# A change to a kernel

A Trainium2 kernel in raw Bass. Each change is traced through the code before it is run; then its result is given, and at the end why.

## The inputs

The reference program's inputs, by name, type and shape:

~~~text
x: float32 [32, 64, 512]
ctx_4096: float32 [32, 64, 512]
g_xattn: float32 [1]
g_ffn: float32 [1]
L0_xattn_Wq: float32 [4096, 512]
L0_xattn_Wk: float32 [1024, 512]
L0_xattn_Wv: float32 [1024, 512]
L0_xattn_Wd: float32 [512, 4096]
L0_ffn_qweight: int32 [512, 384]
L0_ffn_weight_scale: float32 [512, 1]
L0_ffn_weight_zero_point: float32 [512, 1]
L0_ffn_bias: float32 [512]
~~~

## The kernel

This version passes the check below. Parts that the changes do not touch are left out, as marked.

~~~python
from contextlib import ExitStack
import concourse.bass as bass
from concourse import mybir
F32 = mybir.dt.float32
F16 = mybir.dt.float16
BF16 = mybir.dt.bfloat16
I32 = mybir.dt.int32
ALU = mybir.AluOpType
ACT = mybir.ActivationFunctionType
AX = mybir.AxisListType
P = 128
B, S, D = 32, 64, 512
HEADS, GROUPS, DK = 32, 8, 128
HPG = HEADS // GROUPS
KC = D // P
TOKENS = B * S
BT = 512
BLOCKS = TOKENS // BT
TILES = BT // P
# ... lines 20 to 23 left out
HB = BT // 2
HK = D // 2
HI, LO = 0, 1
# ... lines 27 to 41 left out
NORMS = ((1, 0), (1, 1), (2, 0), (1, 2), (2, 1), (1, 3), (2, 2), (2, 3))
DVE_LO = (1, 3, 28, 29, 30, 31)
C0_DVE = (2, 3)
FFN_DVE = tuple(range(12, 16))
def build(nc, x, ctxT, wqT, wkT, wvT, wdT, g_x, g_f, qw, w_scale, w_zero, bias, out):
    with ExitStack() as stack:
# ... lines 48 to 51 left out
        def sem(name):
            return stack.enter_context(nc.semaphore(name))
# ... lines 54 to 57 left out
        kept_s = nc.dram_tensor("kept_s", [GROUPS, P, 2 * HPG * KC * DK], F16).ap()
# ... lines 59 to 61 left out
        raw_q = sb("raw_q", [P, 2, HPG, KC, DK])
        raw_kv = sb("raw_kv", [P, 4, KC, DK])
        raw_k = raw_kv[:, 0:2, :, :]
        raw_v = raw_kv[:, 2:4, :, :]
        raw_d = sb("raw_d", [P, 2, HPG, D])
# ... lines 67 to 69 left out
        wd = sb("wd", [P, 2, HPG, D], F16)
        q = sb("q", [P, 2, BPB, HALVES, HPG, HQ], F16)
# ... lines 72 to 74 left out
        sc = sb("sc", [P, HALVES, BPB, S])
        pr = sb("pr", [P, HALVES, BPB, 2, S], F16)
# ... lines 77 to 93 stand in the diff
        ff_rows = sb("ff_rows", [P, 3, D])
        ZERO_ROW, SCALE_ROW, BIAS_ROW = range(3)
        xn = sb("xn", [P, TILES, D])
        xh = sb("xh", [P, TILES, 2, D], F16)
        junk = sb("junk", [P, 2 * D], BF16)
# ... lines 99 to 104 stand in the diff
        ones = small[:, 0:1]
        odd = small[:, 1:3]
# ... lines 107 to 127 left out
        w_mul = sb("w_mul", [P, GROUPS + 1, 4])
# ... lines 129 to 136 left out
        py = [bank("py0"), bank("py1")]
# ... lines 138 to 145 left out
        def pair(name):
            return [sem(name + "0"), sem(name + "1")]
        wq_ld, wk_ld, wv_ld, wd_ld = pair("wq_ld"), pair("wk_ld"), pair("wv_ld"), pair("wd_ld")
# ... lines 149 to 155 stand in the diff
        r_mm, p1_ok, p5_ok, u2_ok = sem("r_mm"), sem("p1_ok"), sem("p5_ok"), sem("u2_ok")
        c11_ok, c12_ok, c22_ok = sem("c11_ok"), sem("c12_ok"), sem("c22_ok")
# ... lines 158 to 165 left out
        w_ss_ok, w_nm, w_exp_ok, w_mul_ok, w_pow_ok = [
            sem(s) for s in ("w_ss_ok", "w_nm", "w_exp_ok", "w_mul_ok", "w_pow_ok")]
# ... lines 168 to 171 left out
        wq_hi, wq_lo = sem("wq_hi"), sem("wq_lo")
        wk_hi, wk_lo = sem("wk_hi"), sem("wk_lo")
        wv_hi, wv_lo = sem("wv_hi"), sem("wv_lo")
        wd_hi, wd_lo = sem("wd_hi"), sem("wd_lo")
# ... lines 176 to 182 left out
        q_mm, q_hi, q_lo = sem("q_mm"), sem("q_hi"), sem("q_lo")
# ... lines 184 to 192 left out
        ffw_int, ffw_sum, ffw_ok, odd_ok = sem("ffw_int"), sem("ffw_sum"), sem("ffw_ok"), sem("odd_ok")
# ... lines 194 to 197 left out
        def wait(eng, s, count):
            if count > 0:
                eng.wait_ge(s, count)
# ... lines 201 to 212 left out
        def squares_done(s):
            return 4 + 6 * s if s < GROUPS else 4 + 6 * (GROUPS - 1) + 2
# ... lines 215 to 225 left out
        def wait_x_lo(eng, t):
            if t in DVE_LO:
                eng.wait_ge(xd_lo, DVE_LO.index(t) + 1)
# ... lines 229 to 233 left out
        LATE = tuple(range((BLOCKS - 2) * TILES, (BLOCKS - 1) * TILES))
        FINAL = len(NORMS) - 1
        BY_PE = (0, 1, FINAL)
        def tile_count(t):
            return BY_PE.index(t // TILES) * TILES + t % TILES
        def transposed(eng, call):
            if call in BY_PE:
# ... lines 241 to 247 stand in the diff
        def pair_count(m, r):
            return 2 * (m - FIRST_FAST) + r + 1
        def run_count(m, r, i):
            return len(RUN) * (m - FIRST_FAST) + RUN.index((r, i)) + 1
        def deferred(n):
            return fast(n + 2)
        def half(bank):
            return bank[:, 0:HB]
        BANK_X, BANK_Y, BANK_Z = (pa[0], av[1]), (pa[1], pa[1]), (av[0], av[0])
        def quadrant(c, r, head, tokens):
# ... lines 258 to 274 stand in the diff
            eng.wait_ge(t12_ld, 16 * 16 * blocks)
            eng.wait_ge(t3_ld, 16 * 8 * blocks)
            eng.wait_ge(t4_ld, 16 * 8 * blocks)
        def ffn_of(n):
            g, tb = n % GROUPS, n // GROUPS
            if g == 3 and 0 < tb < BLOCKS - 1:
# ... lines 281 to 286 left out
        def _(sp):
            def load_qkv(g):
                par = g % 2
                if g >= 2:
                    sp.wait_ge(wq_hi, 4 * (g - 1))
                    sp.wait_ge(wq_lo, 4 * (g - 1))
                sp.dma_start(raw_q[:, par, :, :, :],
                             wqT[g].rearrange("p (h k n) -> p h k n", h=HPG, k=KC)).then_inc(wq_ld[par], 16)
                if g >= 2:
                    sp.wait_ge(wk_hi, g - 1)
                    sp.wait_ge(wk_lo, g - 1)
                sp.dma_start(raw_k[:, par, :, :], wkT[g].rearrange("p (k n) -> p k n", k=KC)).then_inc(wk_ld[par], 16)
                if g >= 2:
                    sp.wait_ge(wv_hi, g - 1)
                    sp.wait_ge(wv_lo, g - 1)
# ... lines 302 to 339 left out
            def back_d_last():
                sp.wait_ge(q_mm, 4 * (STEPS - 1))
# ... lines 342 to 349 left out
            def load_block(tb):
                wait(sp, stored, 16 * TILES * (tb - 2))
# ... lines 352 to 357 left out
            def transpose_norm(call, some):
                which, tb = NORMS[call]
                if which == 1:
                    wait(sp, q_mm, 4 * GROUPS * (tb - 1))
                    wait(sp, f_mm, TILES * (tb - 1))
                else:
                    sp.wait_ge(q_mm, 4 * GROUPS * (tb + 1))
                for t, c, i in some:
                    sp.wait_ge(x_hi, TILES * call + t + 1)
                    wait_x_lo(sp, TILES * call + t)
# ... lines 368 to 380 stand in the diff
                g, tb = n % GROUPS, n // GROUPS
                few = 4 if fast(n + 1) else 8
                if tb > 0 and g in (1, 2):
                    call = NORMS.index((2, tb - 1))
                    transpose_norm(call, transposes(call)[16 * (g - 1):16 * (g - 1) + few])
                if 0 < tb < BLOCKS - 1:
# ... lines 387 to 394 stand in the diff
                if tb > 0 and g in (1, 2):
                    call = NORMS.index((2, tb - 1))
# ... lines 397 to 427 stand in the diff
                        sp.dma_start(ff_raw[j::4, i, :], qw[word, rows, :]).then_inc(ff_ld, 16)
# ... lines 429 to 431 left out
            def store(t):
                if t in FFN_DVE:
                    sp.wait_ge(out_dve, FFN_DVE.index(t) + 1)
# ... lines 435 to 439 left out
            for half in range(2):
                sp.dma_start(raw_q[:, 0, 2 * half:2 * half + 2, :, :].rearrange("p h k n -> p (h k n)"),
                             wqT[0][:, half * 2 * D:(half + 1) * 2 * D]).then_inc(wq0_ld[half], 16)
# ... lines 443 to 453 left out
            for n in range(STEPS):
# ... lines 455 to 463 left out
                if g == 1 and tb + 1 < BLOCKS:
# ... lines 465 to 467 left out
                if tb == 0:
                    keep_d(g)
                    if g + 2 < GROUPS:
# ... lines 471 to 477 stand in the diff
                    back_d(n)
                transpose_rest(n)
                if m < STEPS:
                    duplicate_v(m)
# ... lines 482 to 493 stand in the diff
        @block.gpsimd
        def _(pool):
# ... lines 496 to 513 left out
            def weight_lo(out, raw, hi, scale, done):
                nonlocal scaled
                scaled += 1
                pool.tensor_scalar(raw, raw, scale, None, ALU.mult).then_inc(w_scaled, 1)
                pool.wait_ge(w_scaled, scaled)
                pool.tensor_tensor(out, raw, hi, ALU.subtract).then_inc(done, 1)
            def split_wd(g, h):
                pool.wait_ge(wd_hi, 4 * g + h + 1)
                weight_lo(wd[:, LO, h, :], raw_d[:, g % 2, h, :], wd[:, HI, h, :], w_mul[:, g + 1, 3:4], wd_lo)
            def split_wk(g):
                pool.wait_ge(wk_hi, g + 1)
                pool.wait_ge(wk_lo, g)
                weight_lo(wk[:, g % 2, LO, :, :], raw_k[:, g % 2, :, :], wk[:, g % 2, HI, :, :], w_mul[:, g, 1:2], wk_lo)
            def split_wv(g):
                pool.wait_ge(wv_hi, g + 1)
                pool.wait_ge(wv_lo, g)
# ... lines 530 to 534 left out
            def ln_rstd(call):
# ... lines 536 to 542 left out
                for i in range(3):
                    y = rs[:, i, :]
                    chained(pool.tensor_tensor(rs_t[:, :], y, y, ALU.mult))
                    chained(pool.tensor_tensor(rs_t[:, :], rs_t[:, :], half_var[:, :], ALU.mult))
                    chained(pool.tensor_scalar(rs_t[:, :], rs_t[:, :], 1.5, 1.0 if i < 2 else XN_SCALE,
# ... lines 548 to 555 stand in the diff
                pool.tensor_tensor(a21, a11, a21, ALU.subtract).then_inc(s_mix, 1)
                pool.wait_ge(s_mix, 4 * g + 2)
                pool.tensor_tensor(a11, a22, a11, ALU.subtract).then_inc(s_mix, 1)
# ... lines 559 to 565 stand in the diff
                wait_x_lo(pool, TILES * (call + 1) - 1)
                b11, b21 = xn[:, 0:2, 0:HK], xn[:, 0:2, HK:D]
                b12, b22 = xn[:, 2:4, 0:HK], xn[:, 2:4, HK:D]
                pool.tensor_tensor(b12, b12, b11, ALU.subtract).then_inc(t_mix, 1)
                pool.wait_ge(t_mix, done + 1)
                pool.tensor_tensor(b22, b22, b12, ALU.subtract).then_inc(t_mix, 1)
                pool.wait_ge(t_mix, done + 2)
# ... lines 573 to 579 stand in the diff
                    pool.wait_ge(row_ok, 3)
                pool.wait_ge(xn_ok, TILES * NORMS.index((2, t // TILES)) + t % TILES + 1)
                pool.tensor_tensor(acc(t), acc(t), ff_rows[:, BIAS_ROW, :], ALU.add).then_inc(xb_ok, 1)
            def ffn_add(t):
# ... lines 584 to 586 left out
                pool.tensor_tensor(acc(t), acc(t), part, ALU.add).then_inc(out_pool, 1)
            pool.wait_ge(const_ok, 1 + HPG)
# ... lines 589 to 591 left out
            for n in range(STEPS):
                g, tb = n % GROUPS, n // GROUPS
                call = norm_of(n)
# ... lines 595 to 602 stand in the diff
                        mixed_lo(mix_of(n), t)
                if call is not None:
                    ln_rstd(call)
                if ffn_of(n) is not None and fast(n + 1):
# ... lines 607 to 632 left out
        def _(act):
# ... lines 634 to 715 left out
            def ln_hi(t, summed):
# ... lines 717 to 723 left out
                at = NORMS[call][1] * TILES + t % TILES
                act.activation(xh[:, t % TILES, HI, :], xn[:, t % TILES, :], ACT.Copy,
                               accum_out=x_sum[:, at:at + 1] if summed else None).then_inc(x_hi, 1)
            def ln_out(t):
                act.wait_ge(xT_mm, tile_count(t) + 1)
                par = NORMS[t // TILES][1] % 2
                at = t % TILES * P
# ... lines 731 to 738 left out
            def p_transposed(n, p):
                act.wait_ge(pT_mm, 2 * n + p + 1)
                act.copy(pT[:, :, :, p * HQ:(p + 1) * HQ],
                         pp[:, :].bitcast(F16).rearrange("p (b h s) -> p b h s", b=BPB, h=HPG)).then_inc(pT_ok, 1)
            def av_part(n, j):
                act.wait_ge(av_mm, 4 * n + j + 1)
                for bb in range(2):
                    at = (2 * j + bb) * S
# ... lines 747 to 750 left out
            def copy_p1(m, r):
                act.wait_ge(r_mm, run_count(m, r, 1))
                wait(act, quad_lo, 3 * (pair_count(m, r) - 3) + 1)
                act.copy(p1[:, r, :], half(BANK_X[r])).then_inc(p1_ok, 1)
            def copy_p5(m, r):
                act.wait_ge(r_mm, run_count(m, r, 5))
                wait(act, quad_lo, 3 * (pair_count(m, r) - 2) + 2)
                act.copy(p5, half(BANK_Y[r])).then_inc(p5_ok, 1)
            def copy_u2(m, r):
                act.wait_ge(r_mm, run_count(m, r, 6))
                wait(act, quad_lo, 3 * (pair_count(m, r) - 1))
# ... lines 762 to 765 left out
            def hi_11(m, r):
                quad_hi(c11_ok, pair_count(m, r), r, 0, 0, p1[:, r, :]).then_inc(quad_hi_ok, 1)
            def hi_22(m, r):
                quad_hi(c22_ok, pair_count(m, r), r, 1, 1, p5).then_inc(quad_hi_ok, 1)
            def hi_12(m, r):
# ... lines 771 to 798 stand in the diff
            squares_q(0, 0)
# ... lines 800 to 819 left out
            for n in range(STEPS):
# ... lines 821 to 831 left out
                if fast(m):
# ... lines 833 to 843 left out
                    p_part(n, 1)
# ... lines 845 to 852 stand in the diff
                    hi_21(m, 1)
# ... lines 854 to 858 left out
                    if g in (5, 6) and tb + 1 < BLOCKS:
# ... lines 860 to 900 left out
                av_part(n, 0)
# ... lines 902 to 909 stand in the diff
                    squares_d(2, 0)
                    squares_d(2, 1)
                if g in (5, 6) and tb + 1 < BLOCKS:
                    split_ctx(tb + 1, (0, 1) if g == 5 else (2, 3))
                av_part(n, 2)
                if prep:
                    for h in range(HPG):
# ... lines 917 to 942 left out
        def _(dve):
# ... lines 944 to 959 left out
            def weight_scale(s, cols):
                powers_of_two(pp[:, cols], w_exp[:, cols], w_pow[:, s, cols], w_mul[:, s, cols],
                              w_nm, w_exp_ok, w_mul_ok, w_pow_ok, scale_count(s, cols.start))
# ... lines 963 to 975 left out
            def block_factors(tb):
# ... lines 977 to 983 left out
                at = slice(tb * GROUPS, (tb + 1) * GROUPS)
# ... lines 985 to 989 left out
            def lo_part(out, in0, scale, hi, done):
                dve.scalar_tensor_tensor(out=out, in0=in0, scalar=scale, in1=hi,
                                         op0=ALU.mult, op1=ALU.subtract).then_inc(done, 1)
# ... lines 993 to 1010 left out
            def add_11(m, r):
                dve.wait_ge(r_mm, run_count(m, r, 2))
                dve.wait_ge(p1_ok, pair_count(m, r))
                dve.tensor_tensor(p1[:, r, :], half(BANK_Z[r]), p1[:, r, :], ALU.add).then_inc(c11_ok, 1)
            def add_22(m, r):
                dve.wait_ge(r_mm, run_count(m, r, 7))
                dve.wait_ge(p5_ok, pair_count(m, r))
                dve.tensor_tensor(p5, half(BANK_X[r]), p5, ALU.add).then_inc(c22_ok, 1)
            def add_12(m, r):
                dve.wait_ge(r_mm, run_count(m, r, 3))
                dve.wait_ge(u2_ok, pair_count(m, r))
                dve.tensor_tensor(u2, half(BANK_Y[r]), u2, ALU.add).then_inc(c12_ok, 1)
            def quad_low(m, r, at, head, tokens, part):
                dve.wait_ge(quad_hi_ok, 3 * pair_count(m, r) - 3 + at)
# ... lines 1025 to 1033 left out
                quad_low(m, r, 3, 0, 1, u2)
            def lo_21(m, r):
# ... lines 1036 to 1046 stand in the diff
            def v_part(m):
                dve.wait_ge(v_hi, m + 1)
                lo_part(v_nat[:, :, LO, :], pa[1][:, :].rearrange("p (t n) -> p t n", t=TILES), K_SCALE,
                        v_nat[:, :, HI, :], v_lo)
            def scores(n, p):
                dve.wait_ge(s_mm, 2 * n + p + 1)
                dve.scalar_tensor_tensor(out=sc[:, p, :, 0:keys(p)], in0=(pp, ps)[p][:, 0:BPB * keys(p)].rearrange("p (b s) -> p b s", b=BPB),
                                         scalar=f_score[:, n:n + 1], in1=mask[:, :, S - keys(p):S].to_broadcast([P, BPB, keys(p)]),
                                         op0=ALU.mult, op1=ALU.add).then_inc(s_masked, 1)
# ... lines 1056 to 1061 left out
            def normalise(n, p):
                dve.wait_ge(exp_ok, 2 * n + p + 1)
                dve.tensor_reduce(row_sum[:, p, :], sc[:, p, :, 0:keys(p)], AX.X, ALU.add).then_inc(sum_ok, 1)
# ... lines 1065 to 1067 left out
                dve.scalar_tensor_tensor(out=sc[:, p, :, 0:keys(p)], in0=sc[:, p, :, 0:keys(p)], scalar=P_SCALE,
                                         in1=row_inv[:, p, :].unsqueeze(2).to_broadcast([P, BPB, keys(p)]),
                                         op0=ALU.mult, op1=ALU.mult).then_inc(norm_ok, 1)
# ... lines 1071 to 1074 left out
            def av_part(n, j):
                dve.wait_ge(av_hi, 4 * n + j + 1)
                for bb in range(2):
                    at = (2 * j + bb) * S
                    last = dve.scalar_tensor_tensor(
# ... lines 1080 to 1110 left out
            def ln_stats_of(call, pair):
                before = 4 * call + 2 * pair
                two = slice(pair, pair + 2)
# ... lines 1114 to 1118 left out
                dve.tensor_scalar(half_var[:, two], mv[:, two, 1], LN_EPS, -0.5, ALU.add, ALU.mult).then_inc(seed_ok, 1)
# ... lines 1120 to 1123 left out
                dve.tensor_scalar(rs[:, 0, two].bitcast(I32), rs_bits[:, two], -1.0, float(RSQRT_MAGIC),
                                  ALU.mult, ALU.add).then_inc(seed_ok, 1)
                dve.wait_ge(seed_ok, before + 4)
            def rstd_here(before, at):
# ... lines 1128 to 1133 left out
                for i in range(3):
# ... lines 1135 to 1137 left out
                    if i < 2:
                        chained(dve.scalar_tensor_tensor(out=rs[:, i + 1, at], in0=rs_u[:, at], scalar=1.5, in1=y,
                                                         op0=ALU.add, op1=ALU.mult))
                chained(dve.tensor_scalar(rs_u[:, at], rs_u[:, at], 1.5, XN_SCALE, ALU.add, ALU.mult))
                chained(dve.tensor_tensor(rstd[:, at], rs_u[:, at], rs[:, 2, at], ALU.mult))
            def ln_norm(t):
                call, at = t // TILES, t % TILES
                which, tb = NORMS[call]
                if 0 < call < len(NORMS) - 1:
# ... lines 1147 to 1154 stand in the diff
                dve.wait_ge(x_hi, t + 1)
                dve.wait_ge(xn_ok, t + 1)
                dve.tensor_tensor(xh[:, t % TILES, LO, :], xn[:, t % TILES, :], xh[:, t % TILES, HI, :],
                                  ALU.subtract).then_inc(xd_lo, 1)
            def second_rows():
                dve.tensor_reduce(odd[:, 0:1], ident[:, :].rearrange("p (i j) -> p j i", j=4)[:, 1, :], AX.X,
                                  ALU.add).then_inc(odd_ok, 1)
                dve.wait_ge(odd_ok, 1)
                dve.tensor_scalar(odd[:, 1:2], odd[:, 0:1], -1.0, None, ALU.mult).then_inc(odd_ok, 1)
                dve.wait_ge(odd_ok, 2)
# ... lines 1165 to 1182 stand in the diff
                dve.tensor_scalar(ff_rows[:, BIAS_ROW, :], ff_rows[:, BIAS_ROW, :], tg[:, 1:2], None,
                                  ALU.mult).then_inc(row_ok, 1)
                dve.wait_ge(row_ok, 1)
                dve.scalar_tensor_tensor(out=ff_rows[:, ZERO_ROW, :], in0=ff_rows[:, ZERO_ROW, :], scalar=-1.0,
                                         in1=ff_rows[:, SCALE_ROW, :], op0=ALU.mult, op1=ALU.mult).then_inc(row_ok, 1)
                dve.wait_ge(row_ok, 3)
            def ffn_zero(t):
                dve.wait_ge(xb_ok, t + 1)
                dve.wait_ge(x_hi, TILES * NORMS.index((2, t // TILES)) + t % TILES + 1)
                dve.scalar_tensor_tensor(out=acc(t), in0=ff_rows[:, ZERO_ROW, :], scalar=x_sum[:, t:t + 1],
                                         in1=acc(t), op0=ALU.mult, op1=ALU.add).then_inc(xr_ok, 1)
# ... lines 1194 to 1205 stand in the diff
            def ffn_result(t):
                dve.wait_ge(xr_ok, t + 1)
                dve.wait_ge(f_scaled, t + 1)
                dve.tensor_tensor(acc(t), acc(t), xn[:, t % TILES, :], ALU.add).then_inc(out_dve, 1)
# ... lines 1210 to 1238 left out
            dve.tensor_scalar(tgy[:, :], tg[:, 0:1], Y_UNSCALE, None, ALU.mult).then_inc(tgy_ok, 1)
            dve.wait_ge(tgy_ok, 1)
# ... lines 1241 to 1252 stand in the diff
                call = norm_of(n)
                ffn = ffn_of(n)
                prep = tb == 0 and g + 2 < GROUPS
                t0 = ffn * TILES if ffn is not None else 0
# ... lines 1257 to 1266 left out
                if fast(m):
# ... lines 1268 to 1287 left out
                    lo_12(m, 1)
# ... lines 1289 to 1299 stand in the diff
                    if ffn is not None:
                        ffn_scaled(t0 + 1)
                        ffn_scaled(t0 + 2)
                    if call is not None and g == 0:
# ... lines 1304 to 1339 left out
                for j in range(TILES):
# ... lines 1341 to 1362 left out
                    if g == norm_step(tb) - 1 and tb + 1 < BLOCKS:
                        if j < 2:
                            ln_bn(NORMS.index((1, tb + 1)), 2 + j)
                        elif j == 2:
                            ln_stats(NORMS.index((1, tb + 1)))
                    if n == GROUPS and j == 0:
# ... lines 1369 to 1376 stand in the diff
            scores(n, 0)
# ... lines 1378 to 1421 left out
        def _(pe):
# ... lines 1423 to 1431 left out
            def q_unit(m, h):
                g, tb = m % GROUPS, m // GROUPS
                if tb == 0:
                    pe.wait_ge(wq_hi, 4 * g + h + 1)
                    pe.wait_ge(wq_lo, 4 * g + h + 1)
                elif h == 0:
                    pe.wait_ge(q_back[m % 2], backs(m))
                if h == 0:
                    if g == 0:
                        transposed(pe, NORMS.index((1, tb)))
                    wait(pe, k_hi, m)
                    wait(pe, k_lo, m)
                elif h == 1:
                    wait(pe, v_hi, m)
                    wait(pe, v_lo, m)
# ... lines 1447 to 1449 left out
                product(pa[h % 2][:, :], lambda a, i: wq[:, m % 2, a, h, i, :], lambda b, i: xT[:, tb % 2, b, i, :],
                        KC).then_inc(q_mm, 1)
            def run(m, r, i):
                tb = m // GROUPS
# ... lines 1454 to 1464 stand in the diff
                    pe.wait_ge(k_lo, m)
                elif (r, i) == (0, 5):
                    pe.wait_ge(v_hi, m)
                    pe.wait_ge(v_lo, m)
                elif (r, i) == (0, 2):
# ... lines 1470 to 1480 left out
                elif i == 7:
                    pe.wait_ge(u2_ok, pair_count(m, r))
                elif i == 3:
                    pe.wait_ge(p5_ok, pair_count(m, r))
                elif i == 4:
# ... lines 1486 to 1496 stand in the diff
                w_half = 0 if i in (1, 6, 7) else 2
                b = xT[:, par, :, :, :] if i in (1, 2, 3) else tT[par]
                b_half = 0 if i in (1, 5, 7) else 2
                at = slice(HB, BT) if i in (3, 5, 6) else slice(0, HB)
# ... lines 1501 to 1507 left out
                if i == 4:
                    last.then_inc(q_mm, 2)
                else:
                    last.then_inc(r_mm, 1)
            def k_unit(m):
                g, tb = m % GROUPS, m // GROUPS
                if tb == 0:
                    pe.wait_ge(wk_hi, g + 1)
                    pe.wait_ge(wk_lo, g + 1)
                else:
                    pe.wait_ge(k_back[m % 2], backs(m))
                pe.wait_ge(q_hi, 4 * m + (2 if fast(m) else 3))
                pe.wait_ge(q_lo, 4 * m + (2 if fast(m) else 3))
# ... lines 1521 to 1529 left out
            def v_unit(m, tiles):
                g, tb = m % GROUPS, m // GROUPS
                if 0 in tiles:
                    if tb == 0:
                        pe.wait_ge(wv_hi, g + 1)
                        pe.wait_ge(wv_lo, g + 1)
                    else:
                        pe.wait_ge(v_back[m % 2], backs(m))
                    if fast(m):
                        pe.wait_ge(c12_ok, pair_count(m, 1))
                    else:
                        pe.wait_ge(q_hi, 4 * m + 4)
                        pe.wait_ge(q_lo, 4 * m + 4)
                for t in tiles:
                    at = slice(t * P, (t + 1) * P)
                    last = product(pa[1][:, at], lambda a, i: cT[:, tb % 2, a, i, at],
                                   lambda b, i: wv[:, m % 2, b, i, :], KC)
                if TILES - 1 in tiles:
                    last.then_inc(v_mm, 1)
# ... lines 1549 to 1617 left out
            def ln_transpose(t, av_before):
# ... lines 1619 to 1624 left out
                for c in (HI, LO):
                    for i in range(KC):
                        part = xh[:, t % TILES, c, i * P:(i + 1) * P]
                        at = (c * KC + i) * P
# ... lines 1629 to 1663 left out
            def weight_norms(first, last, ready, c_before=0):
# ... lines 1665 to 1667 left out
                done = pe.matmul(pp[:, first:last + 1], ones[:, :].to_broadcast([P, P]), w_ss[:, first:last + 1],
                                 start=True, stop=not halves)
                if halves:
                    at = slice(halves[0], halves[-1] + 1, 3)
                    more = slice(4 + halves[0] // 3, 5 + halves[-1] // 3)
                    done = pe.matmul(pp[:, at], ones[:, :].to_broadcast([P, P]), w_ss[:, more],
                                     start=False, stop=True)
                done.then_inc(w_nm, 1)
# ... lines 1676 to 1693 left out
            k_unit(0)
# ... lines 1695 to 1703 stand in the diff
                ffn = ffn_of(n)
                t0 = ffn * TILES if ffn is not None else 0
                score_unit(n, 0)
                score_unit(n, 1)
                if fast(m):
# ... lines 1709 to 1847 left out
~~~

## The check

Each version is built for the chip and then run in the instruction-level simulator with its race detector on. The run must end, and the outputs must be finite and agree with the reference within bounds. A version can fail by a data race, a semaphore race, a deadlock, NaN or inf, wrong values, a read of memory that it has not written, or a refusal by the build. The simulator fills memory that was never written with NaN and refuses most reads of bytes that still belong to an earlier tile.

## Change 1, to the kernel above

~~~diff
--- before.py
+++ after.py
@@ -77,17 +77,15 @@
         pT = sb("pT", [P, BPB, HPG, S], F16)
         att = sb("att", [P, 2, HPG, BT], F16)
         c_raw = sb("c_raw", [P, KC, BT])
-        ff_raw = raw_q[:, 0, :, :, :].rearrange("p h k n -> p h (k n)").bitcast(I32)
-        ff_int = raw_d[:, 0, :, :].bitcast(I32)
-        ff_sum = raw_d[:, 1, :, :]
         tT = [raw[:, 0, :, :, :].rearrange("p h k n -> p (h k n)").bitcast(F16).rearrange(
-            "p (c k n) -> p c k n", c=2, k=KC) for raw in (raw_q, raw_d.rearrange("p c h (k n) -> p c h k n", k=KC))]
+            "p (c k n) -> p c k n", c=2, k=KC) for raw in (raw_q, raw_q)]
         ws = [raw[:, 1, :, :, :].rearrange("p h k n -> p (h k n)").bitcast(F16).rearrange(
             "p (c h k n) -> p c h k n", c=2, h=HPG, k=KC)
             for raw in (raw_q, raw_d.rearrange("p c h (k n) -> p c h k n", k=KC))]
-        raw_s = raw_d[:, 0, :, :]
+        raw_s = [raw_d[:, 0, :, :], raw_q[:, 0, :, :, :].rearrange("p h k n -> p h (k n)")]
         th = raw_kv.rearrange("p a k n -> p (a k n)").bitcast(F16).rearrange("p (t c n) -> p t c n", t=TILES, c=2)
         xs = raw_kv.rearrange("p t k n -> p t (k n)")
+        ff_raw = raw_kv.rearrange("p t k n -> p t (k n)").bitcast(I32)
         wd_last = raw_q[:, 1, :, :, :].rearrange("p h k n -> p (h k n)").bitcast(F16).rearrange(
             "p (c h n) -> p c h n", c=2, h=HPG)
         ff_w = sb("ff_w", [P, KC, D], F16)
@@ -99,6 +97,8 @@
         u2 = junk[:, 0:D].bitcast(F32)
         p5 = junk[:, D:2 * D].bitcast(F32)
         p1 = sb("p1", [P, 2, HB])
+        ff_int = p1[:, :, :].rearrange("p r n -> p (r n)").bitcast(I32)
+        ff_sum = junk[:, :].bitcast(F32)
         ident = sb("ident", [P, P], F16)
         mask = sb("mask", [P, 1, S])
         small = sb("small", [P, 70])
@@ -149,7 +149,7 @@
         q_kept, k_kept, v_kept, d_kept = sem("q_kept"), sem("k_kept"), sem("v_kept"), sem("d_kept")
         q_back, k_back, v_back, d_back = pair("q_back"), pair("k_back"), pair("v_back"), sem("d_back")
         d_last = sem("d_last")
-        s_ld, s_kept, s_back = sem("s_ld"), sem("s_kept"), pair("s_back")
+        s_ld, s_kept, s_back = pair("s_ld"), pair("s_kept"), pair("s_back")
         s_mix, s_hi, s_lo = sem("s_mix"), sem("s_hi"), sem("s_lo")
         t_mix, t_hi, t_lo = sem("t_mix"), sem("t_hi"), sem("t_lo")
         t12_ld, t3_ld, t4_ld = sem("t12_ld"), sem("t3_ld"), sem("t4_ld")
@@ -241,7 +241,8 @@
                 eng.wait_ge(xT_ok, tile_count(TILES * (call + 1) - 1) + 1)
             else:
                 eng.wait_ge(xT_ld, 16 * sum(len(transposes(c)) for c in range(2, call + 1)))
-        FIRST_FAST = 2 * GROUPS
+        FIRST_FAST = 3 * GROUPS
+        FIRST_BLOCK = FIRST_FAST // GROUPS
         RUN = ((0, 1), (0, 5), (0, 2), (0, 6), (0, 7), (0, 3), (1, 1), (1, 5), (1, 2), (1, 6), (1, 7), (1, 3))
         def fast(m):
             return FIRST_FAST <= m < STEPS
@@ -258,17 +259,18 @@
             return q[:, c, tokens * BPB // 2:(tokens + 1) * BPB // 2, :, 2 * r + head, :]
         def by_batch(part):
             return part.rearrange("p (b u s) -> p b u s", b=BPB // 2, u=HALVES)
+        def stage_uses(g):
+            return [e for e in range(g) if STAGE[e] == STAGE[g]]
         def mixing(n):
-            if n in (FIRST_FAST - 3, FIRST_FAST - 2):
-                return n - (FIRST_FAST - 3)
-            g = n - (FIRST_FAST - 2)
-            return g if 2 <= g < GROUPS else None
+            g = n - (BLOCKS * 2 + 5)
+            return (g,) if 0 <= g < GROUPS else ()
+        STAGE = (0,) * GROUPS
         def mix_of(n):
             g, tb = n % GROUPS, n // GROUPS
-            return tb + 1 if g == 4 and 0 < tb < BLOCKS - 1 else None
+            return tb + 1 if g == 4 and FIRST_BLOCK <= tb + 1 < BLOCKS else None
         def transposes(call):
             return [(t, c, i) for t in range(TILES) for c in (HI, LO) for i in range(KC)
-                    if NORMS[call][0] == 2 or t < 2 or i >= 2]
+                    if NORMS[call][0] == 2 or NORMS[call][1] < FIRST_BLOCK or t < 2 or i >= 2]
         MIXED = ([(t, c, i) for t in (2, 3) for c in (HI, LO) for i in range(KC)]
                  + [(t, c, i) for i_half in ((0, 1), (2, 3)) for t in (0, 1) for c in (HI, LO) for i in i_half])
         def mixed_done(eng, blocks):
@@ -368,13 +370,10 @@
                     sp.dma_start(xT[:, tb % 2, c, i, t * P:(t + 1) * P], xh[:, t, c, i * P:(i + 1) * P],
                                  transpose=True).then_inc(xT_ld, 16)
             def transpose_mixed(tb, some):
-                if tb == 2:
-                    sp.wait_ge(ffw_ok, KC)
-                else:
-                    sp.wait_ge(s_lo, HPG * GROUPS)
+                sp.wait_ge(s_lo, HPG * GROUPS)
                 for t, c, i in some:
-                    sp.wait_ge(t_hi, TILES * (tb - 2) + t + 1)
-                    sp.wait_ge(t_lo, TILES * (tb - 2) + t + 1)
+                    sp.wait_ge(t_hi, TILES * (tb - FIRST_BLOCK) + t + 1)
+                    sp.wait_ge(t_lo, TILES * (tb - FIRST_BLOCK) + t + 1)
                     sp.dma_start(tT[tb % 2][:, c, i, t * P:(t + 1) * P], th[:, t, c, i * P:(i + 1) * P],
                                  transpose=True).then_inc(t12_ld if t >= 2 else t3_ld if i < 2 else t4_ld, 16)
             def transpose_first(n):
@@ -387,8 +386,8 @@
                     call = NORMS.index((1, tb + 1))
                     if g in (4, 5):
                         transpose_norm(call, transposes(call)[16 * (g - 4):16 * (g - 4) + few])
-                    elif g == 6 and tb == 1:
-                        transpose_mixed(tb + 1, MIXED[12:20])
+                    elif g == 6 and tb + 1 >= FIRST_BLOCK:
+                        transpose_mixed(tb + 1, MIXED[12:16 if fast(n + 1) else 20])
             def transpose_rest(n):
                 g, tb = n % GROUPS, n // GROUPS
                 few = 4 if fast(n + 1) else 8
@@ -397,31 +396,32 @@
                     transpose_norm(call, transposes(call)[16 * (g - 1) + few:16 * g])
                 if 0 < tb < BLOCKS - 1:
                     call = NORMS.index((1, tb + 1))
-                    if g == 4:
-                        transpose_norm(call, transposes(call)[few:16])
-                    elif g == 5:
-                        transpose_norm(call, transposes(call)[16 + few:24])
-                        if tb == 1:
-                            transpose_mixed(tb + 1, MIXED[0:12])
-                    elif g == 6:
-                        transpose_mixed(tb + 1, MIXED[20:32] if tb == 1 else MIXED[12:32])
+                    if g in (4, 5):
+                        transpose_norm(call, transposes(call)[16 * (g - 4) + few:16 * (g - 3)])
+                    if g == 5 and tb + 1 >= FIRST_BLOCK:
+                        transpose_mixed(tb + 1, MIXED[0:12])
+                    elif g == 6 and tb + 1 >= FIRST_BLOCK:
+                        transpose_mixed(tb + 1, MIXED[16 if fast(n + 1) else 20:32])
             def load_mix(g):
-                if g == 0:
-                    sp.wait_ge(ffw_ok, KC)
+                if stage_uses(g):
+                    sp.wait_ge(s_lo, HPG * (stage_uses(g)[-1] + 1))
                 else:
-                    sp.wait_ge(s_lo, HPG * g)
-                sp.dma_start(raw_s, wqT[g].rearrange("p (h n) -> p h n", h=HPG)).then_inc(s_ld, 16)
+                    sp.wait_ge(wq_lo, HPG * GROUPS)
+                    sp.wait_ge(wq_hi, HPG * GROUPS)
+                    sp.wait_ge(wd_lo, HPG * GROUPS)
+                    sp.wait_ge(wd_hi, HPG * GROUPS)
+                sp.dma_start(raw_s[STAGE[g]], wqT[g].rearrange("p (h n) -> p h n", h=HPG)).then_inc(s_ld[STAGE[g]], 16)
             def keep_mix(g):
                 sp.wait_ge(s_hi, HPG * (g + 1))
                 sp.wait_ge(s_lo, HPG * (g + 1))
-                sp.dma_start(kept_s[g], ws[g % 2].rearrange("p c h k n -> p (c h k n)")).then_inc(s_kept, 16)
+                sp.dma_start(kept_s[g], ws[g % 2].rearrange("p c h k n -> p (c h k n)")).then_inc(s_kept[g % 2], 16)
             def back_mix(m):
                 sp.wait_ge(q_mm, 4 * (m - 1))
-                sp.wait_ge(s_kept, 16 * GROUPS)
+                sp.wait_ge(s_kept[m % 2], 16 * GROUPS // 2)
                 sp.dma_start(ws[m % 2].rearrange("p c h k n -> p (c h k n)"), kept_s[m % GROUPS]).then_inc(s_back[m % 2], 16)
             def load_ffn():
-                sp.wait_ge(wq_lo, 4 * GROUPS)
-                sp.wait_ge(wq_hi, 4 * GROUPS)
+                sp.wait_ge(wk_lo, GROUPS)
+                sp.wait_ge(wv_lo, GROUPS)
                 for i in range(KC):
                     rows = slice(i * P // 4, (i + 1) * P // 4)
                     for j, word in enumerate((0, 0, 1, 2)):
@@ -471,7 +471,7 @@
                         load_d(g + 2)
                 if GROUPS <= m + 1 < STEPS:
                     back_qkv(m + 1)
-                if m + 1 >= FIRST_FAST + GROUPS and fast(m + 1):
+                if fast(m + 1):
                     back_mix(m + 1)
                 transpose_first(n)
                 if fast(m) and n < LAST:
@@ -482,12 +482,10 @@
                 if ffn_of(n) is not None:
                     for t in range(ffn_of(n) * TILES, (ffn_of(n) + 1) * TILES):
                         store(t)
-                if mixing(n) is not None:
-                    keep_mix(mixing(n))
-                if mixing(n + 1) is not None:
-                    load_mix(mixing(n + 1))
-                if g == 5 and tb == 2:
-                    transpose_mixed(tb + 1, MIXED[0:12])
+                for done in mixing(n):
+                    keep_mix(done)
+                for done in mixing(n + 1):
+                    load_mix(done)
             for t in LATE[:2] + FFN_DVE[:2] + LATE[2:] + FFN_DVE[2:]:
                 store(t)
             sp.wait_ge(stored, 16 * BLOCKS * TILES)
@@ -548,8 +546,8 @@
                                                ALU.add, ALU.mult))
                     chained(pool.tensor_tensor(rs[:, i + 1, :] if i < 2 else rstd[:, :], rs_t[:, :], y, ALU.mult))
             def mix_weights(g):
-                pool.wait_ge(s_ld, 16 * (g + 1))
-                two = raw_s.rearrange("p (r e) n -> p r e n", e=2)
+                pool.wait_ge(s_ld[STAGE[g]], 16 * (len(stage_uses(g)) + 1))
+                two = raw_s[STAGE[g]].rearrange("p (r e) n -> p r e n", e=2)
                 a11, a12 = two[:, :, 0, 0:HK], two[:, :, 0, HK:D]
                 a21, a22 = two[:, :, 1, 0:HK], two[:, :, 1, HK:D]
                 pool.tensor_tensor(a22, a22, a21, ALU.add).then_inc(s_mix, 1)
@@ -559,7 +557,7 @@
                 pool.wait_ge(s_mix, 4 * g + 3)
                 pool.tensor_tensor(a12, a12, a11, ALU.subtract).then_inc(s_mix, 1)
             def mix_norm(tb):
-                call, done = NORMS.index((1, tb)), 4 * (tb - 2)
+                call, done = NORMS.index((1, tb)), 4 * (tb - FIRST_BLOCK)
                 if fast(GROUPS * (tb - 1) + 5):
                     pool.wait_ge(q_lo, 4 * (GROUPS * (tb - 1) + 5) + 2)
                 pool.wait_ge(x_hi, TILES * (call + 1))
@@ -573,7 +571,7 @@
                 pool.tensor_tensor(b21, b21, b22, ALU.subtract).then_inc(t_mix, 1)
                 pool.tensor_tensor(b11, b22, b11, ALU.subtract).then_inc(t_mix, 1)
             def mixed_lo(tb, t):
-                pool.wait_ge(t_hi, TILES * (tb - 2) + t + 1)
+                pool.wait_ge(t_hi, TILES * (tb - FIRST_BLOCK) + t + 1)
                 pool.tensor_tensor(th[:, t, LO, :], xn[:, t, :], th[:, t, HI, :], ALU.subtract).then_inc(t_lo, 1)
             def residual(t):
                 if t == 0:
@@ -595,8 +593,8 @@
                 if n == 0:
                     split_wk(1)
                     split_wv(1)
-                if mixing(n) is not None:
-                    mix_weights(mixing(n))
+                for some in mixing(n):
+                    mix_weights(some)
                 if mix_of(n) is not None:
                     mix_norm(mix_of(n))
                     for t in range(TILES):
@@ -771,28 +769,22 @@
                 quad_hi(c12_ok, pair_count(m, r), r, 0, 1, u2).then_inc(quad_hi_ok, 1)
             def hi_21(m, r):
                 quad_hi(q_mm, 4 * m + 2 * r + 2, r, 1, 0, half(BANK_X[r])).then_inc(q_hi, 2)
-            def mix_hi(g, heads):
-                if 0 in heads:
-                    act.wait_ge(s_mix, 4 * (g + 1))
-                    if g == 0:
-                        act.wait_ge(wq_lo, HPG * GROUPS)
-                    elif g == 1:
-                        act.wait_ge(ffw_ok, KC)
-                    else:
-                        act.wait_ge(q_mm, 4 * (FIRST_FAST + g - 1))
-                        act.wait_ge(s_kept, 16 * (g - 1))
-                for h in heads:
-                    act.activation(ws[g % 2][:, HI, h, :, :], raw_s[:, h, :].rearrange("p (k n) -> p k n", k=KC),
+            def mix_hi(g):
+                act.wait_ge(s_mix, 4 * (g + 1))
+                if g < 2:
+                    act.wait_ge(wq_lo, HPG * GROUPS)
+                    act.wait_ge(wd_lo, HPG * GROUPS)
+                else:
+                    act.wait_ge(s_kept[g % 2], 16 * (g // 2))
+                for h in range(HPG):
+                    act.activation(ws[g % 2][:, HI, h, :, :], raw_s[STAGE[g]][:, h, :].rearrange("p (k n) -> p k n", k=KC),
                                    ACT.Copy, scale=w_mul[:, g, 0:1]).then_inc(s_hi, 1)
             def mixed_hi(tb, t):
                 if t == 0:
-                    act.wait_ge(t_mix, 4 * (tb - 1))
+                    act.wait_ge(t_mix, 4 * (tb - FIRST_BLOCK + 1))
                     act.wait_ge(out_pool, TILES * (tb - 1))
-                    if tb == 2:
-                        act.wait_ge(wk_lo, GROUPS)
-                        act.wait_ge(wv_lo, GROUPS)
-                    else:
-                        mixed_done(act, 1)
+                    if tb > FIRST_BLOCK:
+                        mixed_done(act, tb - FIRST_BLOCK)
                 act.activation(th[:, t, HI, :], xn[:, t, :], ACT.Copy).then_inc(t_hi, 1)
             act.wait_ge(const_0, 1)
             act.activation(primed[:, :], ones[:, :], ACT.Exp)
@@ -845,8 +837,6 @@
                     copy_p5(m, 1)
                     copy_u2(m, 1)
                     hi_11(m, 1)
-                    if mixing(n) is not None:
-                        mix_hi(mixing(n), range(HPG))
                     hi_22(m, 1)
                     hi_12(m, 1)
                     p_transposed(n, 0)
@@ -902,8 +892,8 @@
                 av_part(n, 1)
                 if ahead:
                     v_part(m)
-                if mixing(n) is not None:
-                    mix_hi(mixing(n), range(HPG))
+                for some in mixing(n):
+                    mix_hi(some)
                 if prep:
                     squares_kv(g + 2)
                 if n == 0:
@@ -1036,11 +1026,10 @@
                 dve.wait_ge(q_hi, 4 * m + 2 * r + 2)
                 dve.scalar_tensor_tensor(out=quadrant(LO, r, 1, 0), in0=by_batch(half(BANK_X[r])), scalar=Q_SCALE,
                                          in1=quadrant(HI, r, 1, 0), op0=ALU.mult, op1=ALU.subtract).then_inc(q_lo, 2)
-            def mix_lo(g, heads):
-                for h in heads:
-                    dve.wait_ge(s_hi, HPG * g + h + 1)
-                    lo_part(ws[g % 2][:, LO, h, :, :], raw_s[:, h, :].rearrange("p (k n) -> p k n", k=KC),
-                            w_mul[:, g, 0:1], ws[g % 2][:, HI, h, :, :], s_lo)
+            def mix_lo(g, h):
+                dve.wait_ge(s_hi, HPG * g + h + 1)
+                lo_part(ws[g % 2][:, LO, h, :, :], raw_s[STAGE[g]][:, h, :].rearrange("p (k n) -> p k n", k=KC),
+                        w_mul[:, g, 0:1], ws[g % 2][:, HI, h, :, :], s_lo)
             def k_part(m):
                 dve.wait_ge(k_hi, m + 1)
                 lo_part(k[:, LO, :], pa[0][:, :], K_SCALE, k[:, HI, :], k_lo)
@@ -1147,8 +1136,8 @@
                     dve.wait_ge(rs_ok, 12 * call)
                 if call > 0:
                     wait_x_lo(dve, t - TILES)
-                if call > 2 and NORMS[call - 1][0] == 1:
-                    dve.wait_ge(t_lo, TILES * (NORMS[call - 1][1] - 2) + at + 1)
+                if call > 0 and NORMS[call - 1][0] == 1 and NORMS[call - 1][1] >= FIRST_BLOCK:
+                    dve.wait_ge(t_lo, TILES * (NORMS[call - 1][1] - FIRST_BLOCK) + at + 1)
                 dve.tensor_scalar(xn[:, at, :], acc(tb * TILES + at), mv[:, at, 0:1],
                                   rstd[:, at:at + 1], ALU.subtract, ALU.mult).then_inc(xn_ok, 1)
             def ln_lo(t):
@@ -1165,18 +1154,18 @@
             def ffn_weight(i):
                 if i == 0:
                     dve.wait_ge(ff_ld, 16 * (4 * KC + 3))
-                    dve.wait_ge(wd_hi, 4 * GROUPS)
-                    dve.wait_ge(wd_lo, 4 * GROUPS)
-                dve.tensor_scalar(ff_int[:, i, :], ff_raw[:, i, :], 0, 63,
+                    dve.wait_ge(w_ss_ok, squares_done(GROUPS))
+                wait(dve, ffw_ok, i)
+                dve.tensor_scalar(ff_int, ff_raw[:, i, :], 0, 63,
                                   ALU.logical_shift_right, ALU.bitwise_and).then_inc(ffw_int, 1)
                 dve.tensor_scalar(ff_raw[:, i, :], ff_raw[:, i, :], 6, 63,
                                   ALU.logical_shift_right, ALU.bitwise_and).then_inc(ffw_int, 1)
                 dve.wait_ge(ffw_int, 2 * i + 2)
-                dve.scalar_tensor_tensor(out=ff_sum[:, i, :], in0=ff_raw[:, i, :], scalar=odd[:, 0:1],
-                                         in1=ff_int[:, i, :], op0=ALU.mult, op1=ALU.add).then_inc(ffw_sum, 1)
+                dve.scalar_tensor_tensor(out=ff_sum, in0=ff_raw[:, i, :], scalar=odd[:, 0:1],
+                                         in1=ff_int, op0=ALU.mult, op1=ALU.add).then_inc(ffw_sum, 1)
                 dve.wait_ge(ffw_sum, i + 1)
-                dve.scalar_tensor_tensor(out=ff_w[:, i, :], in0=ff_int[:, i, :], scalar=odd[:, 1:2],
-                                         in1=ff_sum[:, i, :], op0=ALU.mult, op1=ALU.add).then_inc(ffw_ok, 1)
+                dve.scalar_tensor_tensor(out=ff_w[:, i, :], in0=ff_int, scalar=odd[:, 1:2],
+                                         in1=ff_sum, op0=ALU.mult, op1=ALU.add).then_inc(ffw_ok, 1)
             def ffn_rows():
                 dve.tensor_scalar(ff_rows[:, SCALE_ROW, :], ff_rows[:, SCALE_ROW, :], tg[:, 1:2], 1.0 / XN_SCALE,
                                   ALU.mult, ALU.mult).then_inc(row_ok, 1)
@@ -1194,12 +1183,10 @@
             def ffn_scaled(t):
                 wait_x_lo(dve, TILES * NORMS.index((2, t // TILES)) + t % TILES)
                 dve.wait_ge(f_mm, t + 1)
-                if t == 0:
-                    dve.wait_ge(wk_lo, GROUPS)
-                    dve.wait_ge(wv_lo, GROUPS)
-                elif t % TILES == 0 and t not in FFN_DVE:
+                if t % TILES == 0 and t > 0 and t not in FFN_DVE:
                     dve.wait_ge(out_pool, t)
-                    mixed_done(dve, t // TILES)
+                    if t // TILES + 2 > FIRST_BLOCK:
+                        mixed_done(dve, t // TILES + 2 - FIRST_BLOCK)
                 bank, part = pa if t in LATE else py, xn if t in FFN_DVE else xs
                 dve.tensor_tensor(part[:, t % TILES, :], bank[t % 2][:, :], ff_rows[:, SCALE_ROW, :],
                                   ALU.mult).then_inc(f_scaled, 1)
@@ -1241,12 +1228,12 @@
             ctx_factors(0)
             k_part(0)
             weight_scale(1, slice(0, 1))
+            weight_scale(1, slice(1, 3))
             dve.wait_ge(w_mul_ok, 3)
             for h in range(2):
                 high(wq[:, 1, HI, h, :, :], raw_q[:, 1, h, :, :], w_mul[:, 1, 0:1], wq_hi)
                 split_wq(1, h)
             v_part(0)
-            weight_scale(1, slice(1, 3))
             dve.wait_ge(const_ok, 1 + HPG)
             for n in range(LAST):
                 g, tb, m = n % GROUPS, n // GROUPS, n + 1
@@ -1289,11 +1276,7 @@
                     lo_21(m, 1)
                     if ffn is not None:
                         ffn_scaled(t0)
-                    if mixing(n) is not None:
-                        mix_lo(mixing(n), (0, 1))
                     k_part(m)
-                    if mixing(n) is not None:
-                        mix_lo(mixing(n), (2, 3))
                     if g == 1 and tb == BLOCKS - 1:
                         for t in LATE:
                             ffn_zero(t)
@@ -1369,8 +1352,8 @@
                         second_rows()
                     if n in (GROUPS + 1, GROUPS + 2) and j % 2 == 1:
                         ffn_weight(2 * (n - GROUPS - 1) + j // 2)
-                    if mixing(n) is not None and not fast(m):
-                        mix_lo(mixing(n), (j,))
+                    for some in mixing(n):
+                        mix_lo(some, j)
                 if n == GROUPS:
                     ffn_rows()
             n, last = LAST, len(NORMS) - 1
@@ -1454,11 +1437,7 @@
                 par = tb % 2
                 if (r, i) == (0, 1):
                     pe.wait_ge(q_back[m % 2], backs(m))
-                    if m < FIRST_FAST + GROUPS:
-                        pe.wait_ge(s_hi, HPG * (m - FIRST_FAST + 1))
-                        pe.wait_ge(s_lo, HPG * (m - FIRST_FAST + 1))
-                    else:
-                        pe.wait_ge(s_back[m % 2], 16 * ((m - FIRST_FAST - GROUPS) // 2 + 1))
+                    pe.wait_ge(s_back[m % 2], 16 * ((m - FIRST_FAST) // 2 + 1))
                     if m % GROUPS == 0:
                         transposed(pe, NORMS.index((1, tb)))
                     pe.wait_ge(k_hi, m)
@@ -1486,11 +1465,11 @@
                     pe.wait_ge(c22_ok, pair_count(m, r))
                 if m % GROUPS == 0 and r == 0:
                     if i == 5:
-                        pe.wait_ge(t12_ld, 16 * 16 * (tb - 1))
+                        pe.wait_ge(t12_ld, 16 * 16 * (tb - FIRST_BLOCK + 1))
                     elif i == 7:
-                        pe.wait_ge(t3_ld, 16 * 8 * (tb - 1))
+                        pe.wait_ge(t3_ld, 16 * 8 * (tb - FIRST_BLOCK + 1))
                     elif i == 4:
-                        pe.wait_ge(t4_ld, 16 * 8 * (tb - 1))
+                        pe.wait_ge(t4_ld, 16 * 8 * (tb - FIRST_BLOCK + 1))
                 bank = (BANK_X if i in (1, 6, 7, 4) else BANK_Y if i in (5, 3) else BANK_Z)[r]
                 a = wq[:, m % 2, :, :, :, :] if i in (1, 2, 4) else ws[m % 2]
                 head = 2 * r + (1 if i in (4, 5, 7) else 0)
@@ -1695,9 +1674,9 @@
             v_unit(0, range(TILES // 2))
             pe.wait_ge(w_exp_ok, 2)
             weight_norms(0, 0, 6)
-            v_unit(0, range(TILES // 2, TILES))
             pe.wait_ge(w_exp_ok, 3)
             weight_norms(1, 2, squares_done(1) - 2)
+            v_unit(0, range(TILES // 2, TILES))
             for n in range(LAST):
                 g, tb, m = n % GROUPS, n // GROUPS, n + 1
                 call = norm_of(n)
~~~

### Trace

1. The hunks, in order.
   - Buffers: `ff_raw` moves to `raw_kv`, `ff_int` to `p1`, `ff_sum` to `junk`. Both `tT` become `raw_q[:,0]`, and `raw_s` becomes a list.
   - Semaphores: `s_ld` and `s_kept` become pairs.
   - Schedule: `FIRST_FAST` goes from 16 to 24. `mixing` covers n = 13..20, `mix_of` is n = 20 only, and `transposes` is full for blocks below 3.
   - SP: `transpose_mixed`, its first/rest slices, `load_mix`, `keep_mix`, `back_mix`, `load_ffn` and the loop tail change.
   - Pool: `mix_weights`, `mix_norm` and `mixed_lo` get new counts.
   - ACT: `mix_hi` and `mixed_hi` change, and the fast-path mixing call goes.
   - DVE: `mix_lo`, the `ln_norm` wait, `ffn_weight` and `ffn_scaled` change; one `weight_scale` moves earlier.
   - PE: `run` waits for `s_back` and shifted transpose counts; `weight_norms(1, 2, ...)` precedes the second half of `v_unit(0)`.

2. Shapes. `raw_kv` viewed as "p t (k n)" is [128,4,512], the shape that `ff_raw[j::4, i, :]` needs. `p1` is 2*256 fp32 words, so `ff_int` is [128,512]. `junk` is 1024 bf16, so `ff_sum` is 512 fp32. Both equal D. Partition starts do not change, and no new SBUF tensor is allocated.

3. `load_ffn` over `raw_kv`. Are its old readers finished? Pool's `weight_lo` scales raw in place and then reads it for `wk_lo`/`wv_lo`, after waiting for `wk_hi`/`wv_hi`. SP waits for `wk_lo, GROUPS` and `wv_lo, GROUPS`, so all eight groups in both parities are consumed. The squares feed `w_mul`, which those parts need. The new waits name exactly the memory that is reused.

4. `ffn_weight` with single-slot scratch. At i = 0 it waits for `ff_ld` and `w_ss_ok, squares_done(8)` = 4+42+2 = 48, the last value of that formula, so counted squares have left `junk`. At i = 1, `wait(dve, ffw_ok, 1)` precedes the overwrite of `ff_int`, and the last reader of `ff_int` and `ff_sum` at i = 0 is the instruction that increments `ffw_ok`. At i = 3 the wait is 3. Inside one trip, `ffw_int` 2i+2 and `ffw_sum` i+1 order the reads after the writes, which matters because the Trainium skill's VectorE page says that the pipeline drain does not make a same-engine read-after-write safe. Any other ACT writer of `junk`, for instance in context preparation, is left out.

5. `p1` and `junk` later. `copy_p1`, `copy_p5` and `copy_u2` first run for m = 24, while `ffn_weight` ends at n = 10. PE's block-0 FFN and many DVE-to-ACT handoffs lie between. No overlap is visible.

6. `raw_kv` after `ff_raw`. `ffn_scaled(0)` lost its `wk_lo` wait. DVE has itself waited for `ff_ld`, whose DMA followed those waits, and the last reads of `ff_raw` passed `ffw_sum`. For t = 4, `out_pool` 4 is awaited and 1+2 > 3 is false; no `th` exists yet. For t = 8, `mixed_done(dve, 1)` requires 256, 128 and 128. `mixed_hi(3, 0)` waits for `out_pool` 8, so Pool has read the `xs` tiles of block 1. Each handover has its wait.

7. Mixing, first trip. SP at the end of n = 12 runs `load_mix(0)`: `stage_uses(0)` is empty, so it waits for `wq` and `wd` hi and lo at 32 and writes `raw_d[:,0]`. Pool at n = 13 waits for `s_ld[0]` 16*(0+1). ACT waits for `s_mix` 4, and for `wq_lo` and `wd_lo` 32 because g < 2; this frees `ws[0]` = `raw_q[:,1]` and `ws[1]` = `raw_d[:,1]`. DVE's `mix_lo(0, j)` waits for `s_hi` j+1.
   Middle, g = 4 at n = 17: the load waited for `s_lo` 16, Pool waits for `s_ld[0]` 80, and ACT for `s_kept[0]` 32, which stores 0 and 2 provide.
   Last, g = 7 at n = 20: `s_lo` 28, `s_ld[0]` 128, `s_kept[1]` 48 from stores 1, 3 and 5.

8. Can one semaphore be met by two DMAs in flight? The DMA page warns that two transfers sharing a semaphore can fill each other's count. `load_mix(g)` follows `s_lo` 4g, which descends from the previous load's full count. `keep_mix(g)` waits for `s_hi`, which followed the full count of store g-2 on the same parity. So each semaphore has one transfer in flight.

9. `back_mix`. It starts at n = 22 with m = 24: `q_mm` 92 and `s_kept[0]` 64, which is four stores. m = 25 needs `s_kept[1]` 64, m = 31 needs `q_mm` 120. The reader of `ws[m % 2]` at m-2 is covered by 4*(m-1). PE waits for `s_back[0]` 16 at m = 24 and `s_back[1]` 64 at m = 31; each parity gets four loads.

10. Mixed transposes. At n = 21, `MIXED[0:12]`; at n = 22, `fast(23)` is false, so [12:20] and then [20:32]. All 32 are issued, 16 of them with t >= 2. PE waits for 256, 128 and 128 at tb = 3. The destination `raw_q[:,0]` was free from `load_mix(0)`'s `wq` waits on the same SP stream. All transposes printed here issue from SP, so no second transpose stream appears.

11. Ordinary transposes. Block 2 is no longer fast and needs every chunk: g = 4 gives [0:8] and [8:16], g = 5 gives [16:24] and [24:32]. Block 3 has 24, so its last slice is empty and only waits. `transposed` sums the same function, so the counts agree.

12. Overwriting `xn`. In `ln_norm`, call 6 follows (1,3) and waits for `t_lo` at+1. Call 4 follows (1,2), no longer mixed, and keeps `wait_x_lo`, whose tail is left out.

13. Deadlock around n = 19 and 20. SP at 19 stores tiles 4..7 (`out_pool` 8) before `load_mix(7)`, which Pool needs at the top of n = 20. Is `ffn_add` in Pool's step 19? The earlier version had `mixed_lo` at n = 12 depending on block 0's adds, and nothing printed at the top of the step performs them; so the non-fast step 11 did, and step 19 takes that path now. At n = 20 Pool runs `mix_weights(7)` before `mix_norm(3)`, so ACT's `mix_hi(7)` does not depend on the normalised rows. ACT's `mixed_hi` placement is left out.

14. Prologue. DVE's `weight_scale(1, slice(1, 3))` needs PE's `weight_norms(1, 2, 8)`, which waits for `w_exp_ok` 3 from the preceding `weight_scale`; no cycle there. PE now needs `w_ss_ok` 8 before the second half of `v_unit(0)`. If ACT evacuated V before squaring K and V of group 1, this would stop; the deciding lines 800 to 819 are left out. DVE and PE are moved consistently, and `w_mul_ok` 3 still names the third scale.

15. Weighing. No printed line gives a race, a wrong count or an illegal operand. The riskiest new access is the one-slot `ff_int`/`ff_sum` scratch, closed by `wait(dve, ffw_ok, i)` and the wait for 48 squares. What remains is a possible hang in the prologue, or an unseen user of `junk`. The forecast is a pass.

Verdict before the run: it passes the check (chance of passing: 77 in 100).

### Result

The version passed the check.

## Why change 1 passed

A near version failed with a data race:

~~~text
RaceCondition: Single-core race (core 0)
WRITE(p1) without proper synchronization with prior op READ(p1) which is DVE instruction #505, but this WRITE is only synchronized with DVE instructions through #504.
Prior Instruction I-4884 : DVE TensorScalarPtr wait:S[ffw_sum]>=1 out=[dt.float16@ff_w_set:[[2048, 128], [1, 512]]] in=[dt.int32@p1_set:[[512, 128], [1, 512]], dt.float32@small_set+2:[[70, 128], [1, 1]], dt.float32@junk_set:[[512, 128], [1, 512]]] op0=AluOpType.mult reverse0=False op1=AluOpType.add reverse1=False apply_transpose=False is_tensor_scalar_addr=False is_scalar_tensor_tensor=True is_tensor_tensor_scan=False negate_second_output=False  update:S[ffw_ok]++1
[cut]
~~~

From that version to this one:

~~~diff
--- before.py
+++ after.py
@@ -150,5 +150,5 @@
         q_back, k_back, v_back, d_back = pair("q_back"), pair("k_back"), pair("v_back"), sem("d_back")
         d_last = sem("d_last")
-        s_ld, s_kept, s_back = pair("s_ld"), sem("s_kept"), pair("s_back")
+        s_ld, s_kept, s_back = pair("s_ld"), pair("s_kept"), pair("s_back")
         s_mix, s_hi, s_lo = sem("s_mix"), sem("s_hi"), sem("s_lo")
         t_mix, t_hi, t_lo = sem("t_mix"), sem("t_hi"), sem("t_lo")
@@ -415,8 +415,8 @@
                 sp.wait_ge(s_hi, HPG * (g + 1))
                 sp.wait_ge(s_lo, HPG * (g + 1))
-                sp.dma_start(kept_s[g], ws[g % 2].rearrange("p c h k n -> p (c h k n)")).then_inc(s_kept, 16)
+                sp.dma_start(kept_s[g], ws[g % 2].rearrange("p c h k n -> p (c h k n)")).then_inc(s_kept[g % 2], 16)
             def back_mix(m):
                 sp.wait_ge(q_mm, 4 * (m - 1))
-                sp.wait_ge(s_kept, 16 * GROUPS)
+                sp.wait_ge(s_kept[m % 2], 16 * GROUPS // 2)
                 sp.dma_start(ws[m % 2].rearrange("p c h k n -> p (c h k n)"), kept_s[m % GROUPS]).then_inc(s_back[m % 2], 16)
             def load_ffn():
@@ -776,5 +776,5 @@
                     act.wait_ge(wd_lo, HPG * GROUPS)
                 else:
-                    act.wait_ge(s_kept, 16 * (g - 1))
+                    act.wait_ge(s_kept[g % 2], 16 * (g // 2))
                 for h in range(HPG):
                     act.activation(ws[g % 2][:, HI, h, :, :], raw_s[STAGE[g]][:, h, :].rearrange("p (k n) -> p k n", k=KC),
@@ -1156,4 +1156,5 @@
                     dve.wait_ge(ff_ld, 16 * (4 * KC + 3))
                     dve.wait_ge(w_ss_ok, squares_done(GROUPS))
+                wait(dve, ffw_ok, i)
                 dve.tensor_scalar(ff_int, ff_raw[:, i, :], 0, 63,
                                   ALU.logical_shift_right, ALU.bitwise_and).then_inc(ffw_int, 1)
~~~

The most breakable place is the scratch that shrank to one slot: `ff_int` is now all of `p1` and `ff_sum` all of `junk`, reused by each of the four `ffn_weight` trips. In the original kernel, `ff_int[:, i, :]` and `ff_sum[:, i, :]` gave each trip its own row, so no trip overwrote another's input.

The line that keeps reuse right is `wait(dve, ffw_ok, i)`. The last instruction of trip i reads `ff_int` and `ff_sum` and increments `ffw_ok`; trip i+1 waits for i+1 before writing `ff_int`.

The near version lacks that line. Its message names the pair's earlier half: I-4884, DVE #505, which waits `ffw_sum` >= 1, reads `p1` and updates `ffw_ok`. That is trip 0's last instruction. The later WRITE is synchronised only through #504, since DVE had waited for `ffw_sum` 1 but not `ffw_ok` 1. It is likely trip 1's first `tensor_scalar`. The printed part of the message does not name the writing instruction, so the rule rests on the message together with the added DVE wait: even on one engine, this write to `p1` needs a wait or an explicit drain covering the earlier read.

The `s_kept` split also differs. The DMA page warns against two DMAs in flight sharing one semaphore; the near run stopped elsewhere, so the shared form alone is not run. Here the split gives each parity its own count.

On a chip. No chip run of this version is shown, and a pass in the simulator leaves that open.

The trace in hindsight. The forecast was right. Step 4 decided it: it asked about one-slot scratch, ran i = 0, 1 and 3, and found that the last reader of `ff_int` and `ff_sum` increments `ffw_ok`; the near run failed exactly there. Step 8 looked at the other difference, `s_kept` by parity. Recounted: `squares_done(8)` is 48, `s_ld[0]` 80 and 128, `s_kept[1]` 48, `q_mm` 92 and 120, `MIXED` 256, 128 and 128. 

Steps 4, 12, 13 and 14 left doubts on lines not printed: other users of `junk`, the tail of `wait_x_lo`, `ffn_add` in step 19, and the prologue order on ACT. The pass settles them for the simulator only.

To carry over. When per-iteration scratch rows become one reused buffer, find the last reader of the previous trip and check that the next trip's first write comes after a wait or an explicit drain that covers that read, even on the same engine.
